# A change to a kernel

A Trainium2 kernel in Tile for eight cores. Each change is traced through the code before it is run; then its result is given, and at the end why.

## The inputs

From the reference program:

~~~python
kernel_name = 'mk_adaln_d1_jaxref_r8_5e3a0b'
~~~

The reference program's inputs, by name, type and shape, before any split over the cores:

~~~text
L0_attn_x: bfloat16 [4, 1024, 128]
L0_attn_W_q: bfloat16 [128, 128]
L0_attn_W_k: bfloat16 [128, 128]
L0_attn_W_v: bfloat16 [128, 128]
L0_attn_W_o: bfloat16 [128, 128]
L0_ffn_sg: bfloat16 [352, 128]
L0_ffn_su: bfloat16 [352, 128]
L0_ffn_sd: bfloat16 [128, 352]
L0_ffn_rg: bfloat16 [7, 352, 128]
L0_ffn_ru: bfloat16 [7, 352, 128]
L0_ffn_rd: bfloat16 [7, 128, 352]
L0_ffn_wr: bfloat16 [7, 128]
L0_ffn_rb: bfloat16 [7]
L0_c: bfloat16 [4, 128]
L0_wmod: bfloat16 [128, 768]
~~~

## The kernel

This version passes the check below.

~~~python
import numpy as np
import ml_dtypes
import concourse.bass as bass
import concourse.tile as tile
from concourse import mybir
BF = mybir.dt.bfloat16
F32 = mybir.dt.float32
I32 = mybir.dt.int32
U32 = mybir.dt.uint32
ALU = mybir.AluOpType
ACT = mybir.ActivationFunctionType
AX = mybir.AxisListType
NT = 22
I_DIM = 352
EPS = 1e-5
def input_shard_spec():
    return {
        "L0_attn_x": (("core_a", "core_b"), None, None),
        "L0_c": (("core_a", "core_b"), None),
    }
def _tables():
    bf = ml_dtypes.bfloat16
    d = 8
    inv = 10000.0 ** (-2.0 * np.arange(4, dtype=np.float64) / d)
    pos = np.arange(1024, dtype=np.float64)
    ang = pos[None, :] * inv[:, None]
    cos = np.cos(ang)
    sin = np.sin(ang)
    ck = np.zeros((128, 1024))
    sk = np.zeros((128, 1024))
    for p in range(128):
        i = (p % 8) // 2
        ck[p] = cos[i]
        sk[p] = -sin[i] if p % 2 == 0 else sin[i]
    ktab = np.concatenate([ck[:, :512], sk[:, :512], ck[:, 512:], sk[:, 512:]], axis=1).astype(bf)
    sc = 1.0 / np.sqrt(8.0)
    qtab = np.zeros((2, 128, 128 + 512 * 2))
    k = np.arange(128)[None, :]
    i = np.arange(128)[:, None] % 64
    for par in range(2):
        qtab[par, :, 0:128] = np.where(k <= 2 * i + par, 0.0, -30000.0)
        for g in range(2):
            sl = slice(512 * g + par, 512 * g + 512, 2)
            qtab[par, :, 128 + 512 * g : 384 + 512 * g] = ck[:, sl] * sc
            qtab[par, :, 384 + 512 * g : 640 + 512 * g] = sk[:, sl] * sc
    qtab = qtab.astype(bf)
    cst = np.zeros((128, 128 + 128 + 16 + 8))
    cst[:, 0:128] = np.eye(128)
    for p in range(128):
        cst[p ^ 1, 128 + p] = 1.0
        cst[p, 256 + (p // 8) % 8] = 1.0
        cst[p, 264 + (p // 8) % 8] = 1.0
    cst[:, 272:280] = np.arange(8)[None, :]
    return ktab, qtab, cst.astype(bf)
def kernel(tc, ins, outs):
    nc = tc.nc
    out = outs[0]
    V, S, G, T = nc.vector, nc.scalar, nc.gpsimd, nc.tensor
    ktab_np, qtab_np, cst_np = _tables()
    ktab_d = nc.inline_tensor(ktab_np, name="ktab")
    qtab_d = nc.inline_tensor(qtab_np, name="qtab")
    cst_d = nc.inline_tensor(cst_np, name="cst")
    x_in = ins["L0_attn_x"]
    with (
        tc.sbuf_pool(name="const", bufs=1) as cp,
        tc.sbuf_pool(name="work", bufs=2) as wp,
        tc.sbuf_pool(name="pp", bufs=8) as pp,
        tc.psum_pool(name="acc", bufs=1) as ap,
        tc.psum_pool(name="aux", bufs=1) as xp,
    ):
        NOSYNC = mybir.DependencyInfo(mybir.DependencyClass.NoSync, mybir.DependencyReason.DATA)
        def after(a, b):
            tc.add_manual_dep(a.ins, b.ins.name, NOSYNC, reason="order")
        flip = [0, None]
        def aux(shape, dt=F32, name="aux"):
            flip[0] ^= 1
            if flip[1] is not None and flip[0]:
                return flip[1].tile(shape, dt, tag="ax", name=name)
            return xp.tile(shape, dt, tag="aux", name=name)
        zz = cp.tile([128, 288], BF, name="zz")
        V.memset(zz[:], 0.0)
        parp = T.snap(T.partition_id() % 2)
        hp_cm = tc.psum_pool(name="hp", bufs=6)
        hp = hp_cm.__enter__()
        def head(shape, dt=F32, name="head"):
            return hp.tile(shape, dt, tag="hp", name=name)
        wmt = head([128, 512], name="warm")
        def warm(n):
            for _ in range(n):
                T.matmul(wmt[:, 0:256], zz[:, 0:128], zz[:, 0:256], start=True, stop=True)
        warm(14)
        xt = cp.tile([128, 2, 2, 2, 128], BF, name="xt")
        xv = x_in[0, :, :].rearrange("(f k p j) d -> f k p j d", f=2, k=2, j=2)
        cst = cp.tile([128, 280], BF, name="cst")
        cT = cp.tile([128, 1], BF, name="cT")
        wmod = cp.tile([128, 768], BF, name="wmod")
        wnat = cp.tile([128, 4, 128], BF, name="wnat")
        ktab = cp.tile([128, 2, 2, 512], BF, name="ktab")
        qtab = cp.tile([128, 1152], BF, name="qtab")
        xq = cp.tile([128, 4, 128], BF, name="xq")
        gT = cp.tile([128, 1, NT * 128], BF, name="gT")
        uT = cp.tile([128, 1, NT * 128], BF, name="uT")
        dnat = cp.tile([128, NT * 128], BF, name="dnat")
        dsc = cp.tile([128, NT * 128], BF, name="dsc")
        dT = cp.tile([128, NT, 128], BF, name="dT")
        usp = cp.tile([128, 12, 128], BF, name="usp")
        wr = cp.tile([16, 128], BF, name="wr")
        rb = cp.tile([128, 8], BF, name="rb")
        epst = cp.tile([128, 1], F32, name="epst")
        V.memset(epst[:], EPS)
        ebase = cp.tile([128, 2], F32, name="ebase")
        G.memset(ebase[:], float(np.e))
        V.memset(wr[:], 0.0)
        V.memset(rb[:], -1e30)
        sp = nc.sync
        S.dma_start(out=cT[:], in_=ins["L0_c"][:, :].rearrange("o d -> d o"))
        S.dma_start(out=wmod[:, 0:256], in_=ins["L0_wmod"][:, 0:256])
        S.preload_act_table_set("natural_log_exp_and_others")
        for k in range(2):
            sp.dma_start(out=xt[:, 0, k, :, :], in_=xv[0, k])
        wn = ["L0_attn_W_q", "L0_attn_W_k", "L0_attn_W_v", "L0_attn_W_o"]
        sp.dma_start(out=cst[:], in_=cst_d[:, :])
        sp.dma_start(out=wnat[:, 1, :], in_=ins[wn[1]][:, :])
        for i in (0, 2):
            sp.dma_start(out=wnat[:, i, :], in_=ins[wn[i]][:, :])
        pid = sp.partition_id()
        par = sp.snap(pid % 2)
        ktv = ktab_d[:, :].rearrange("p (f c t) -> p f c t", f=2, c=2)
        sp.dma_start(out=ktab[:, 0, :, :], in_=ktv[:, 0, :, :])
        sp.dma_start(out=qtab[:, 0:640], in_=qtab_d[bass.ds(par, 1), :, 0:640].squeeze(0))
        sp.dma_start(out=wmod[:, 256:768], in_=ins["L0_wmod"][:, 256:768])
        for k in range(2):
            sp.dma_start(out=xt[:, 1, k, :, :], in_=xv[1, k])
        sp.dma_start(out=ktab[:, 1, :, :], in_=ktv[:, 1, :, :])
        sp.dma_start(out=qtab[:, 640:1152], in_=qtab_d[bass.ds(par, 1), :, 640:1152].squeeze(0))
        sp.dma_start(out=wnat[:, 3, :], in_=ins[wn[3]][:, :])
        xqv = x_in[0, :, :].rearrange("(b p two) d -> two p b d", two=2, p=128)
        sp.dma_start(out=xq[:], in_=xqv[bass.ds(par, 1), :, :, :].squeeze(0))
        sp.dma_start(out=wr[0:7, :], in_=ins["L0_ffn_wr"][:, :])
        sp.dma_start(out=rb[:, 0:7], in_=ins["L0_ffn_rb"][:].unsqueeze(0).to_broadcast([128, 7]))
        sp.dma_start(out=dnat[:, 0:352], in_=ins["L0_ffn_sd"][:, :])
        sp.dma_start(
            out=dnat[:, 352:2816].rearrange("h (e i) -> h e i", e=7),
            in_=ins["L0_ffn_rd"][:, :, :].rearrange("e h i -> h e i"),
        )
        for t, s_, r_ in ((gT, "L0_ffn_sg", "L0_ffn_rg"), (uT, "L0_ffn_su", "L0_ffn_ru")):
            sp.dma_start_transpose(out=t[:, :, 0:352], in_=ins[s_][:, :])
            sp.dma_start_transpose(out=t[:, :, 352:2816], in_=ins[r_][:, :, :].rearrange("e i h -> (e i) h"))
        ident = cst[:, 0:128]
        perm = cst[:, 128:256]
        hmask = cst[:, 256:272]
        iota8 = cst[:, 272:280]
        hmf = cp.tile([128, 16], F32, name="hmf")
        G.tensor_copy(hmf[:], hmask)
        maskd = qtab[:, 0:128]
        sg = cp.tile([128, 3], F32, name="sg")
        sc = cp.tile([128, 2], BF, name="sc")
        S.activation(sg[:, 0:1], cT[:], ACT.Exp, scale=-1.0)
        S.activation(sg[:, 1:2], sg[:, 0:1], ACT.Ln, bias=1.0)
        S.activation(sg[:, 2:3], sg[:, 1:2], ACT.Exp, scale=-1.0)
        V.tensor_tensor(sg[:, 0:1], sg[:, 2:3], cT[:], ALU.mult)
        V.tensor_copy(sc[:, 0:1], sg[:, 0:1])
        V.tensor_tensor(sc[:, 1:2], sg[:, 0:1], sc[:, 0:1], ALU.subtract)
        mod = cp.tile([128, 6], F32, name="mod")
        modc = cp.tile([128, 4], F32, name="modc")
        def mod_part(i0, i1):
            pm = aux([128, 512], name="pm")
            for i in range(i0, i1):
                T.matmul(pm[:, 2 * i : 2 * i + 2], wmod[:, i * 128 : i * 128 + 128], sc[:], start=True, stop=True)
            V.tensor_reduce(mod[:, i0:i1], pm[:, 2 * i0 : 2 * i1].rearrange("p (i t) -> p i t", t=2), AX.X, ALU.add)
        mod_part(0, 2)
        V.tensor_scalar(modc[:, 0:1], mod[:, 1:2], 1.0, None, ALU.add)
        pw = ap.tile([128, 5, 128], BF, tag="acc", name="pw")
        wT = cp.tile([128, 5, 128], BF, name="wT")
        for i, (k, m) in enumerate(((1, ident), (1, perm), (0, ident), (0, perm), (2, ident))):
            T.transpose(pw[:, i, :], wnat[:, k, :], m)
        warm(4)
        S.activation(wT[:, 0:2, :], pw[:, 0:2, :], ACT.Copy)
        S.activation(wT[:, 2:5, :], pw[:, 2:5, :], ACT.Copy)
        hT = cp.tile([128, 1024], BF, name="hT")
        kT = cp.tile([128, 1024], BF, name="kT")
        vau = cp.tile([128, 8, 16, 9], BF, name="vau")
        qm = cp.tile([128, 2, 8, 256], BF, name="qm")
        pz4 = [cp.tile([128, 4, 256], BF, name=f"pz4_{i}") for i in range(3)]
        pz16 = [cp.tile([128, 16, 128], BF, name=f"pz16_{i}") for i in range(2)]
        G.memset(vau[:], 1.0)
        for t in pz4 + pz16:
            G.memset(t[:, :, 0:64], 0.0)
        def front(hf):
            st = wp.tile([128, 4, 6], F32, name="st")
            mv = wp.tile([128, 4, 2], F32, name="mv")
            rs = wp.tile([128, 4], F32, name="rs")
            rr = wp.tile([128, 4], F32, name="rr")
            mr = wp.tile([128, 1], F32, name="mr")
            xh = wp.tile([128, 4, 128], BF, name="xh")
            xf = xt[:, hf, :, :, :].rearrange("p k j d -> p (k j) d")
            for k in range(4):
                V.bn_stats(st[:, k, :], xf[:, k, :])
            for k in range(4):
                V.bn_aggr(mv[:, k, :], st[:, k, :])
            S.activation(rr[:], mv[:, :, 1], ACT.Ln, bias=epst[:, 0:1])
            S.activation(rs[:], rr[:], ACT.Exp, scale=-0.5)
            if hf == 0:
                pts = [head([128, 2, 128], BF, name="pt")[:] for _ in range(2)]
                V.scalar_tensor_tensor(mr[:], mv[:, 3, 0:1], -1.0, rs[:, 3:4], ALU.mult, ALU.mult)
                S.activation(xh[:, 3, :], xf[:, 3, :], ACT.Identity, scale=rs[:, 3:4], bias=mr[:])
            else:
                ptb = aux([128, 4, 128], BF, name="pt")
                pts = [ptb[:, 0:2, :], ptb[:, 2:4, :]]
            for k in range(4):
                if hf or k < 3:
                    V.tensor_scalar(xh[:, k, :], xf[:, k, :], mv[:, k, 0:1], rs[:, k : k + 1], ALU.subtract, ALU.mult)
                T.transpose(pts[k // 2][:, k % 2, :], xh[:, k, :], ident)
            if hf == 0:
                warm(5)
            h0 = hf * 512
            for k in range(2):
                dst = hT[:, h0 + k * 256 : h0 + k * 256 + 256].rearrange("p (t j) -> p j t", j=2)
                if hf == 0 and k == 1:
                    S.activation(dst, pts[k], ACT.Identity, scale=modc[:, 0:1], bias=mod[:, 0:1])
                else:
                    V.tensor_scalar(dst, pts[k], modc[:, 0:1], mod[:, 0:1], ALU.mult, ALU.add)
            yield
            def pair(wi, rhs, tc_, ts_, dst, names, late=False):
                if hf == 0 and not late:
                    pa_ = head([128, 256], name="pk")[:]
                    pb_ = head([128, 256], name="pk")[:]
                else:
                    pb = aux([128, 2, 256], name="pk")
                    pa_, pb_ = pb[:, 0, :], pb[:, 1, :]
                T.matmul(pa_, wT[:, wi, :], rhs, start=True, stop=True)
                T.matmul(pb_, wT[:, wi + 1, :], rhs, start=True, stop=True)
                if hf == 0 and not late:
                    warm(5)
                t1 = wp.tile([128, 256], BF, name=names + "1")
                t2 = wp.tile([128, 256], BF, name=names + "2")
                a_ = V.tensor_tensor(t1[:], pa_, tc_, ALU.mult)
                if hf == 0 and not late:
                    S.activation(t2[:], pb_, ACT.Copy)
                    V.tensor_tensor(t2[:], t2[:], ts_, ALU.mult)
                else:
                    V.tensor_tensor(t2[:], pb_, ts_, ALU.mult)
                V.tensor_tensor(dst, t1[:], t2[:], ALU.add)
                return a_
            def kpart(k):
                c = h0 + k * 256
                tb = ktab[:, hf, :, k * 256 : k * 256 + 256]
                return pair(0, hT[:, c : c + 256], tb[:, 0, :], tb[:, 1, :], kT[:, c : c + 256], "k", late=(k == 1))
            q3 = wp.tile([128, 256], BF, name="q3")
            def qpart():
                o = 128 + 512 * hf
                return pair(2, hT[:, bass.ds(parp + h0, 256, step=2)], qtab[:, o : o + 256], qtab[:, o + 256 : o + 512], q3[:], "q")
            def mask(h):
                if hf == 0 and h == 3:
                    return S.activation(qm[:, hf, h, :], q3[:], ACT.Copy, scale=hmf[:, 3:4])
                return V.tensor_scalar(qm[:, hf, h, :], q3[:], hmask[:, h : h + 1], None, ALU.mult)
            def vpart():
                pv = aux([128, 4, 128], name="pv")
                for k in range(4):
                    T.matmul(pv[:, k, :], hT[:, h0 + k * 128 : h0 + k * 128 + 128], wT[:, 4, :], start=True, stop=True)
                dst = vau[:, hf * 4 : hf * 4 + 4, :, 0:8]
                src = pv[:].rearrange("p k (h d) -> p k h d", d=8)
                if hf == 0:
                    S.activation(dst, src, ACT.Copy)
                else:
                    V.tensor_copy(dst, src)
            if hf == 0:
                kpart(0)
                qpart()
                ms = [mask(h) for h in range(4)]
                vpart()
                for h in range(4, 8):
                    mask(h)
                after(kpart(1), ms[2])
            else:
                qpart()
                yield
                for h0_ in range(0, 8, 4):
                    for h in range(h0_, h0_ + 4):
                        mask(h)
                    yield
                kpart(0)
                yield
                vpart()
                yield
                kpart(1)
                yield
        cnt = {"z4": 0, "z16": 0}
        last_exp = [None]
        last_sc = [None]
        def attention(Q0, W, kts, hooks={}):
            nblk = W // 128
            g, qo = Q0 // 256, Q0 % 256
            acc = ap.tile([128, 512], F32, tag="acc", name="acc")
            jobs = []
            for kt in kts:
                w = W - max(0, 64 * kt - Q0)
                nb = 512 // w
                for h0 in range(0, 8, nb):
                    jobs.append((kt, h0, nb, w))
            def score(job):
                kt, h0, nb, w = job
                scp = big([128, 2, 512], name="scp")
                diag = 64 * kt >= Q0
                rows = [slice(64 * a, 64 * a + 64) for a in range(2)]
                bias = []
                if diag:
                    for a, r in enumerate(rows):
                        bias.append(T.matmul(
                            scp[:, a, 0 : nb * w].rearrange("p (b c) -> p b c", b=nb)[:, :, 0:64],
                            maskd[r, :],
                            cst[r, 64 * a : 64 * a + 64].unsqueeze(1).to_broadcast([64, nb, 64]),
                            start=True, stop=False, skip_group_check=True,
                        ))
                for i in range(nb):
                    for a, r in enumerate(rows):
                        last_sc[0] = T.matmul(
                            scp[:, a, i * w : i * w + w],
                            kT[r, kt * 128 : kt * 128 + 128],
                            qm[r, g, h0 + i, qo + W - w : qo + W],
                            start=not diag, stop=True, skip_group_check=diag,
                        )
                        if diag:
                            after(last_sc[0], bias[a])
                return scp
            nxt = score(jobs[0])
            z0 = T.matmul(acc[:, 0 : nblk * 144], zz[:, 0:128], zz[:, 0 : nblk * 144], start=True, stop=True)
            after(z0, last_sc[0])
            for ji, (kt, h0, nb, w) in enumerate(jobs):
                scp = nxt
                nh = 2 * nb
                c0 = W - w
                odd = c0 % 128 == 64
                pad = 64 if odd else 0
                if odd:
                    if nh == 4:
                        P = pz4[cnt["z4"] % 3]
                        cnt["z4"] += 1
                    else:
                        P = pz16[cnt["z16"] % 2]
                        cnt["z16"] += 1
                else:
                    P = pp.tile([128, nh, w], BF, tag="P", name="P")
                last_exp[0] = S.activation(
                    P[:, :, pad : pad + w].rearrange("p (a b) c -> p a b c", a=2),
                    scp[:, :, 0 : nb * w].rearrange("p a (b c) -> p a b c", b=nb),
                    ACT.Exp,
                )
                if ji + 1 < len(jobs):
                    nxt = score(jobs[ji + 1])
                for h in hooks.get(ji, ()):
                    h()
                cb = c0 - pad
                for i in range(nh):
                    for b in range(nblk):
                        if 128 * b < cb:
                            continue
                        hd = (i // nb) * 8 + h0 + i % nb
                        a0 = b * 144 + hd * 9
                        mm = T.matmul(
                            acc[:, a0 : a0 + 9],
                            P[:, i, 128 * b - cb : 128 * b - cb + 128],
                            vau[:, kt, hd, :],
                            start=False, stop=False, skip_group_check=True,
                        )
                        after(mm, z0)
            return acc
        NEWTON = 1.0 / 16.0
        wrT = cp.tile([128, 8], F32, name="wrT")
        woT = cp.tile([128, 1, 128], BF, name="woT")
        identf = cp.tile([128, 128], F32, name="identf")
        def late_mod():
            mod_part(2, 6)
            G.tensor_copy(identf[:], ident)
            G.tensor_scalar(modc[:, 1:2], mod[:, 4:5], 1.0, NEWTON, ALU.add, ALU.mult)
            gs = cp.tile([128, 2], F32, name="gs")
            gg = cp.tile([128, 2], F32, name="gg")
            gv = mod[:].rearrange("p (a b) -> p a b", b=3)[:, :, 2]
            G.tensor_scalar(gs[:], gv, 0.0, 2.0, ALU.is_ge, ALU.mult)
            G.tensor_scalar(gs[:], gs[:], -1.0, None, ALU.add)
            G.tensor_tensor(gg[:], gs[:], gv, ALU.mult)
            G.tensor_scalar(gg[:], gg[:], 0.25, None, ALU.max)
            G.tensor_tensor(modc[:, 2:4], gg[:], gs[:], ALU.mult)
            wos = cp.tile([128, 128], BF, name="wos")
            V.tensor_scalar(wos[:], wnat[:, 3, :], modc[:, 2:3], None, ALU.mult)
            sp.dma_start_transpose(out=woT[:], in_=wos[:])
            wrb = cp.tile([128, 1, 16], BF, name="wrb")
            sp.dma_start_transpose(out=wrb[:], in_=wr[:])
            G.tensor_copy(wrT[:], wrb[:, 0, 0:8])
            G.memset(usp[:], 0.0)
            for i, (t, o) in enumerate(((2, 96), (5, 64), (8, 32), (13, 96), (16, 64), (19, 32))):
                G.tensor_copy(usp[:, 2 * i, 0:o], uT[:, 0, t * 128 : t * 128 + o])
                G.tensor_copy(usp[:, 2 * i + 1, o:128], uT[:, 0, t * 128 + o : t * 128 + 128])
        def late_d():
            V.tensor_scalar(dsc[:], dnat[:], modc[:, 3:4], None, ALU.mult)
            sp.dma_start_transpose(out=dT[:], in_=dsc[:])
        res = {}
        def chain(u0, acc, nb, late=False):
            bs = range(nb)
            av = acc[:, 0 : nb * 144].rearrange("p (b h e) -> p b h e", b=nb, e=9)
            rec = wp.tile([128, nb, 16], F32, name="rec")
            V.reciprocal(rec[:], av[:, :, :, 8])
            o = wp.tile([128, nb, 16, 8], BF, name="o")
            V.tensor_tensor(o[:], av[:, :, :, 0:8], rec[:].unsqueeze(3).to_broadcast([128, nb, 16, 8]), ALU.mult)
            yield
            po = aux([128, nb, 128], BF, name="po")
            for b in bs:
                T.transpose(po[:, b, :], o[:, b, :, :].rearrange("p h d -> p (h d)"), ident)
            oT = wp.tile([128, nb, 128], BF, name="oT")
            V.tensor_copy(oT[:], po[:])
            pa = aux([128, nb, 128], name="pa")
            for b in bs:
                T.matmul(pa[:, b, :], oT[:, b, :], woT[:, 0, :], start=True, stop=True)
            x1 = wp.tile([128, nb, 128], F32, name="x1", bufs=3)
            V.tensor_tensor(x1[:], pa[:], xq[:, u0 : u0 + nb, :], ALU.add)
            st = wp.tile([128, nb, 6], F32, name="st2")
            mv = wp.tile([128, nb, 2], F32, name="mv2")
            ve = wp.tile([128, nb], F32, name="ve2")
            for b in bs:
                V.bn_stats(st[:, b, :], x1[:, b, :])
            for b in bs:
                V.bn_aggr(mv[:, b, :], st[:, b, :])
            V.tensor_scalar_add(ve[:], mv[:, :, 1], EPS)
            y = wp.tile([128, nb], F32, name="ry")
            t = wp.tile([128, nb], F32, name="rt")
            yi = wp.tile([128, nb], I32, name="ryi")
            V.tensor_scalar(yi[:], ve[:].bitcast(I32), 1, None, ALU.logical_shift_right)
            V.tensor_scalar(y[:].bitcast(I32), yi[:], -1.0, float(0x5F3759DF), ALU.mult, ALU.add)
            for cc in (-3.0, -12.0):
                for b in bs:
                    V.scalar_tensor_tensor(t[:, b : b + 1], y[:, b : b + 1], ve[:, b : b + 1], y[:, b : b + 1], ALU.mult, ALU.mult)
                V.scalar_tensor_tensor(y[:], t[:], cc, y[:], ALU.add, ALU.mult)
            xh = wp.tile([128, nb, 128], F32, name="xh2")
            p2 = aux([128, nb, 128], F32, name="p2")
            for b in bs:
                V.tensor_scalar(xh[:, b, :], x1[:, b, :], mv[:, b, 0:1], y[:, b : b + 1], ALU.subtract, ALU.mult)
                T.transpose(p2[:, b, :], xh[:, b, :], identf[:])
            h2 = wp.tile([128, nb, 128], BF, name="h2", bufs=3)
            h2f = wp.tile([128, nb, 128], F32, name="h2f")
            V.tensor_scalar(h2[:], p2[:], modc[:, 1:2], mod[:, 3:4], ALU.mult, ALU.add)
            if not late:
                V.tensor_scalar(h2f[:], p2[:], modc[:, 1:2], mod[:, 3:4], ALU.mult, ALU.add)
            else:
                S.activation(h2f[:], p2[:], ACT.Identity, scale=modc[:, 1:2], bias=mod[:, 3:4])
            pl = aux([128, nb, 8], name="pl")
            for b in bs:
                T.matmul(pl[:, b, :], h2f[:, b, :], wrT[:], start=True, stop=True)
            lg = wp.tile([128, nb, 8], F32, name="lg")
            V.tensor_tensor(lg[:], pl[:], rb[:].unsqueeze(1).to_broadcast([128, nb, 8]), ALU.add)
            m8 = wp.tile([128, nb, 8], F32, name="m8")
            i8 = wp.tile([128, nb, 8], U32, name="i8")
            for b in bs:
                V.max(m8[:, b, :], lg[:, b, :])
            dl = wp.tile([128, nb], F32, name="dl")
            V.tensor_tensor(dl[:], m8[:, :, 0], m8[:, :, 1], ALU.subtract)
            for b in bs:
                V.max_index(i8[:, b, :], m8[:, b, :], lg[:, b, :])
            idf = wp.tile([128, nb, 2], F32, name="idf")
            V.tensor_copy(idf[:], i8[:, :, 0:2])
            th = wp.tile([128, nb], F32, name="th")
            ws = wp.tile([128, nb, 2], F32, name="ws")
            if not late:
                nd = wp.tile([128, nb], F32, name="nd")
                G.tensor_scalar(nd[:], dl[:], -1.0, None, ALU.mult)
                G.tensor_tensor(th[:], ebase[:, 0:nb], nd[:], ALU.pow)
                V.tensor_scalar_add(dl[:], th[:], 1.0)
                V.reciprocal(ws[:, :, 0], dl[:])
                V.tensor_tensor(ws[:, :, 1], ws[:, :, 0], th[:], ALU.mult)
            else:
                a_ = S.activation(th[:], dl[:], ACT.Tanh, scale=0.5)
                after(a_, last_exp[0])
                V.tensor_scalar(ws[:, :, 0], th[:], 0.5, 0.5, ALU.mult, ALU.add)
                V.tensor_scalar(ws[:, :, 1], th[:], -0.5, 0.5, ALU.mult, ALU.add)
            wa = wp.tile([128, nb, 8], F32, name="wa")
            wb = wp.tile([128, nb, 8], F32, name="wb")
            wt = wp.tile([128, nb, 8], BF, name="wt")
            for b in bs:
                V.tensor_scalar(wa[:, b, :], iota8, idf[:, b, 0:1], ws[:, b, 0:1], ALU.is_equal, ALU.mult)
                V.tensor_scalar(wb[:, b, :], iota8, idf[:, b, 1:2], ws[:, b, 1:2], ALU.is_equal, ALU.mult)
            V.tensor_tensor(wt[:], wa[:], wb[:], ALU.add)
            h2w = wp.tile([128, 7, nb * 128], BF, name="h2w", bufs=3)
            step_e = 4 // nb
            for e0 in range(0, 7, step_e):
                ne = min(step_e, 7 - e0)
                pb = aux([128, step_e, nb, 128], name="pb")
                for e in range(ne):
                    for b in bs:
                        T.matmul(pb[:, e, b, :], wt[:, b, e0 + e : e0 + e + 1].to_broadcast([128, 128]), ident, start=True, stop=True)
                V.tensor_tensor(
                    h2w[:, e0 : e0 + ne, :],
                    pb[:, 0:ne, :, :].rearrange("p e b t -> p e (b t)"),
                    h2[:].rearrange("p b t -> p (b t)").unsqueeze(1).to_broadcast([128, ne, nb * 128]),
                    ALU.mult,
                )
            res[u0] = (x1, h2[:].rearrange("p b t -> p (b t)"), h2w)
            yield
        straddle = {t: i for i, t in enumerate((2, 5, 8, 13, 16, 19))}
        def up(dst, t, u0, n):
            _, h2, h2w = res[u0]
            e = t * 128 // I_DIM
            ps = [(e, uT[:, 0, t * 128 : t * 128 + 128])]
            if t in straddle:
                i = straddle[t]
                ps = [(e, usp[:, 2 * i, :]), (e + 1, usp[:, 2 * i + 1, :])]
            p = None
            for k, (e, w_) in enumerate(ps):
                r = h2 if e == 0 else h2w[:, e - 1, :]
                mm = T.matmul(dst, w_, r, start=(k == 0), stop=(k == len(ps) - 1))
                if p is not None:
                    after(mm, p)
                p = mm
        gub = cp.tile([128, 11, 2, 512], BF, name="gub")
        npre = [0]
        def pre():
            j = npre[0]
            npre[0] += 1
            t_ = big([128, 2, 2, 256], name="gu")
            for i in range(2):
                T.matmul(t_[:, 0, i, :], gT[:, 0, (2 * j + i) * 128 : (2 * j + i) * 128 + 128], res[0][1], start=True, stop=True)
            for i in range(2):
                up(t_[:, 1, i, :], 2 * j + i, 0, 256)
            V.tensor_copy(gub[:, j, :, :], t_[:].rearrange("p g i t -> p g (i t)"))
        def ffn_b():
            acc = ap.tile([128, 512], F32, tag="acc", name="dn")
            z = T.matmul(acc[:, 0:256], zz[:, 0:128], zz[:, 0:256], start=True, stop=True)
            y = wp.tile([128, 256], BF, name="yb")
            j = 0
            while j < 11:
                if j < npre[0]:
                    n = min(2, npre[0] - j)
                    sl = wp.tile([128, 2, 512], BF, name="slb", bufs=4)
                    a_ = S.activation(sl[:, 0:n, :], gub[:, j : j + n, 0, :], ACT.Silu)
                    after(a_, last_exp[0])
                    hm = wp.tile([128, 2, 512], BF, name="hmb", bufs=4)
                    V.tensor_tensor(hm[:, 0:n, :], gub[:, j : j + n, 1, :], sl[:, 0:n, :], ALU.mult)
                else:
                    n = 1
                    pg = fp.tile([128, 2, 256], F32, tag="f", name="pg")
                    pu = fp.tile([128, 2, 256], F32, tag="f", name="pu")
                    for i in range(2):
                        T.matmul(pg[:, i, :], gT[:, 0, (2 * j + i) * 128 : (2 * j + i) * 128 + 128], res[0][1], start=True, stop=True)
                    for i in range(2):
                        up(pu[:, i, :], 2 * j + i, 0, 256)
                    sl = wp.tile([128, 2, 512], BF, name="slb", bufs=4)
                    a_ = S.activation(sl[:, 0, :], pg[:].rearrange("p i t -> p (i t)"), ACT.Silu)
                    after(a_, last_exp[0])
                    hm = wp.tile([128, 2, 512], BF, name="hmb", bufs=4)
                    V.tensor_tensor(hm[:, 0, :], pu[:].rearrange("p i t -> p (i t)"), sl[:, 0, :], ALU.mult)
                for jj in range(n):
                    for i in range(2):
                        for b in range(2):
                            c = i * 256 + b * 128
                            mm = T.matmul(acc[:, b * 128 : b * 128 + 128], hm[:, jj, c : c + 128], dT[:, 2 * (j + jj) + i, :], start=False, stop=False, skip_group_check=True)
                            after(mm, z)
                j += n
                yield
            V.tensor_tensor(y[:], acc[:, 0:256], res[0][0][:].rearrange("p b d -> p (b d)"), ALU.add)
            res["yb"] = y
        def ffn(u):
            x1, h2, h2w = res[u]
            y = wp.tile([128, 128], BF, name="y")
            acc = dp.tile([128, 512], F32, tag="dn", name="dn")
            prev = None
            for ci, t0 in enumerate(range(0, NT, 4)):
                n = min(4, NT - t0)
                pg = fp.tile([128, 4, 128], F32, tag="f", name="pg")
                pu = fp.tile([128, 4, 128], F32, tag="f", name="pu")
                for i in range(n):
                    t = t0 + i
                    T.matmul(pg[:, i, :], gT[:, 0, t * 128 : t * 128 + 128], h2, start=True, stop=True)
                for i in range(n):
                    up(pu[:, i, :], t0 + i, u, 128)
                sl = wp.tile([128, 4, 128], BF, name="sl", bufs=4)
                a_ = S.activation(sl[:, 0:n, :], pg[:, 0:n, :], ACT.Silu)
                after(a_, last_exp[0])
                hm = wp.tile([128, 4, 128], BF, name="hm", bufs=4)
                if ci % 2 == 1:
                    ub = wp.tile([128, 4, 128], BF, name="ub", bufs=3)
                    a_ = S.activation(ub[:, 0:n, :], pu[:, 0:n, :], ACT.Copy)
                    after(a_, last_exp[0])
                    V.tensor_tensor(hm[:, 0:n, :], ub[:, 0:n, :], sl[:, 0:n, :], ALU.mult)
                else:
                    V.tensor_tensor(hm[:, 0:n, :], pu[:, 0:n, :], sl[:, 0:n, :], ALU.mult)
                for i in range(n):
                    t = t0 + i
                    mm = T.matmul(acc[:, 0:128], hm[:, i, :], dT[:, t, :], start=(t == 0), stop=(t == NT - 1))
                    if prev is not None:
                        after(mm, prev)
                    prev = mm
                yield
            V.tensor_tensor(y[:], acc[:, 0:128], x1[:, 0, :], ALU.add)
            res[f"y{u}"] = y
        ov = out[:, :, :].rearrange("b (q p two) d -> q p b two d", q=4, p=128, two=2)
        def send(q, y):
            ev = cp.tile([128, 8, 128], BF, name=f"every{q}")
            with tc.collective(replica_groups=[list(range(8))], shared_outs=[ev[:]], sems=1) as cc:
                (recv,) = cc.sems
                cc.remote_dma_broadcast_einops(ev[:], y, remote_sem=recv, repeat="R p d -> S p R d")
                cc.wait_inc(recv, 16, acquire=[ev[:]])
            nc.sync.dma_start(out=ov[q], in_=ev[:].rearrange("p (b two) d -> p b two d", two=2))
        for _ in front(0):
            pass
        f1 = front(1)
        def step():
            next(f1, None)
        hp_cm.__exit__(None, None, None)
        sc_pool_cm = tc.psum_pool(name="scp", bufs=3, reuse_waits="tile")
        bp = sc_pool_cm.__enter__()
        def big(shape, dt=F32, name="big"):
            return bp.tile(shape, dt, tag="big", name=name)
        accB = attention(0, 256, (0, 2, 3, 1), {0: [step], 2: [late_mod], 4: [step], 6: [step], 7: [step]})
        chB = chain(0, accB, 2)
        next(chB)
        def drain(gen):
            for _ in gen:
                pass
        accA0 = attention(256, 128, range(6), {0: [step], 1: [step, late_d], 2: [lambda: drain(chB)], 6: [step]})
        chA0 = chain(2, accA0, 1)
        next(chA0)
        accA1 = attention(384, 128, range(8), {1: [lambda: drain(chA0)], 2: [pre], 4: [pre], 6: [pre], 8: [pre], 10: [pre], 12: [pre], 14: [pre]})
        sc_pool_cm.__exit__(None, None, None)
        fp_cm = tc.psum_pool(name="fp", bufs=4, reuse_waits="tile")
        fp = fp_cm.__enter__()
        dp_cm = tc.psum_pool(name="dn", bufs=1, reuse_waits="tile")
        ax_cm = tc.psum_pool(name="ax", bufs=1, reuse_waits="tile")
        ax = ax_cm.__enter__()
        dp = dp_cm.__enter__()
        flip[1] = ax
        drain(chain(3, accA1, 1, late=True))
        drain(ffn(2))
        send(2, res["y2"][:])
        drain(ffn_b())
        send(0, res["yb"][:, 0:128])
        send(1, res["yb"][:, 128:256])
        drain(ffn(3))
        send(3, res["y3"][:])
        dp_cm.__exit__(None, None, None)
        ax_cm.__exit__(None, None, None)
        fp_cm.__exit__(None, None, None)
~~~

## The check

Each version is built for the chip and then run in the instruction-level simulator with its race detector on. The run must end, and the outputs must be finite and agree with the reference within bounds. A version can fail by a data race, a semaphore race, a deadlock, NaN or inf, wrong values, a read of memory that it has not written, or a refusal by the build. The simulator fills memory that was never written with NaN and refuses most reads of bytes that still belong to an earlier tile. Tile gives a tile its slot at its first write; tiles of one tag take their slots in the order in which the code first writes them, while other ready work may be reordered; a deadlock over slots is found when the kernel is built.

## Change 1, to the kernel above

~~~diff
--- before.py
+++ after.py
@@ -35,10 +35,10 @@
     ktab = np.concatenate([ck[:, :512], sk[:, :512], ck[:, 512:], sk[:, 512:]], axis=1).astype(bf)
     sc = 1.0 / np.sqrt(8.0)
     qtab = np.zeros((2, 128, 128 + 512 * 2))
-    k = np.arange(128)[None, :]
-    i = np.arange(128)[:, None] % 64
+    k = np.arange(128)[:, None]
+    i = np.arange(64)[None, :]
     for par in range(2):
-        qtab[par, :, 0:128] = np.where(k <= 2 * i + par, 0.0, -30000.0)
+        qtab[par, :, 0:64] = np.where(k <= 2 * i + par, 0.0, -30000.0)
         for g in range(2):
             sl = slice(512 * g + par, 512 * g + 512, 2)
             qtab[par, :, 128 + 512 * g : 384 + 512 * g] = ck[:, sl] * sc
@@ -48,8 +48,7 @@
     cst[:, 0:128] = np.eye(128)
     for p in range(128):
         cst[p ^ 1, 128 + p] = 1.0
-        cst[p, 256 + (p // 8) % 8] = 1.0
-        cst[p, 264 + (p // 8) % 8] = 1.0
+        cst[p, 256 + p // 8] = 1.0
     cst[:, 272:280] = np.arange(8)[None, :]
     return ktab, qtab, cst.astype(bf)
 def kernel(tc, ins, outs):
@@ -152,7 +151,7 @@
         iota8 = cst[:, 272:280]
         hmf = cp.tile([128, 16], F32, name="hmf")
         G.tensor_copy(hmf[:], hmask)
-        maskd = qtab[:, 0:128]
+        maskd = qtab[:, 0:64]
         sg = cp.tile([128, 3], F32, name="sg")
         sc = cp.tile([128, 2], BF, name="sc")
         S.activation(sg[:, 0:1], cT[:], ACT.Exp, scale=-1.0)
@@ -180,7 +179,7 @@
         hT = cp.tile([128, 1024], BF, name="hT")
         kT = cp.tile([128, 1024], BF, name="kT")
         vau = cp.tile([128, 8, 16, 9], BF, name="vau")
-        qm = cp.tile([128, 2, 8, 256], BF, name="qm")
+        qm = cp.tile([128, 2, 16, 256], BF, name="qm")
         pz4 = [cp.tile([128, 4, 256], BF, name=f"pz4_{i}") for i in range(3)]
         pz16 = [cp.tile([128, 16, 128], BF, name=f"pz16_{i}") for i in range(2)]
         G.memset(vau[:], 1.0)
@@ -269,13 +268,13 @@
                 qpart()
                 ms = [mask(h) for h in range(4)]
                 vpart()
-                for h in range(4, 8):
+                for h in range(4, 16):
                     mask(h)
                 after(kpart(1), ms[2])
             else:
                 qpart()
                 yield
-                for h0_ in range(0, 8, 4):
+                for h0_ in range(0, 16, 4):
                     for h in range(h0_, h0_ + 4):
                         mask(h)
                     yield
@@ -296,32 +295,30 @@
             for kt in kts:
                 w = W - max(0, 64 * kt - Q0)
                 nb = 512 // w
-                for h0 in range(0, 8, nb):
+                nh = 2 * nb
+                for h0 in range(0, 16, nh):
                     jobs.append((kt, h0, nb, w))
             def score(job):
                 kt, h0, nb, w = job
                 scp = big([128, 2, 512], name="scp")
                 diag = 64 * kt >= Q0
-                rows = [slice(64 * a, 64 * a + 64) for a in range(2)]
                 bias = []
-                if diag:
-                    for a, r in enumerate(rows):
-                        bias.append(T.matmul(
-                            scp[:, a, 0 : nb * w].rearrange("p (b c) -> p b c", b=nb)[:, :, 0:64],
-                            maskd[r, :],
-                            cst[r, 64 * a : 64 * a + 64].unsqueeze(1).to_broadcast([64, nb, 64]),
-                            start=True, stop=False, skip_group_check=True,
-                        ))
-                for i in range(nb):
-                    for a, r in enumerate(rows):
-                        last_sc[0] = T.matmul(
-                            scp[:, a, i * w : i * w + w],
-                            kT[r, kt * 128 : kt * 128 + 128],
-                            qm[r, g, h0 + i, qo + W - w : qo + W],
-                            start=not diag, stop=True, skip_group_check=diag,
-                        )
-                        if diag:
-                            after(last_sc[0], bias[a])
+                for a in range(2 if diag else 0):
+                    bias.append(T.matmul(
+                        scp[:, a, 0 : nb * w].rearrange("p (b c) -> p b c", b=nb)[:, :, 0:64],
+                        ident,
+                        maskd.unsqueeze(1).to_broadcast([128, nb, 64]),
+                        start=True, stop=False, skip_group_check=True,
+                    ))
+                for i in range(2 * nb):
+                    last_sc[0] = T.matmul(
+                        scp[:, i // nb, (i % nb) * w : (i % nb) * w + w],
+                        kT[:, kt * 128 : kt * 128 + 128],
+                        qm[:, g, h0 + i, qo + W - w : qo + W],
+                        start=not diag, stop=True, skip_group_check=diag,
+                    )
+                    if diag:
+                        after(last_sc[0], bias[i // nb])
                 return scp
             nxt = score(jobs[0])
             z0 = T.matmul(acc[:, 0 : nblk * 144], zz[:, 0:128], zz[:, 0 : nblk * 144], start=True, stop=True)
@@ -355,7 +352,7 @@
                     for b in range(nblk):
                         if 128 * b < cb:
                             continue
-                        hd = (i // nb) * 8 + h0 + i % nb
+                        hd = h0 + i
                         a0 = b * 144 + hd * 9
                         mm = T.matmul(
                             acc[:, a0 : a0 + 9],
@@ -608,7 +605,7 @@
         bp = sc_pool_cm.__enter__()
         def big(shape, dt=F32, name="big"):
             return bp.tile(shape, dt, tag="big", name=name)
-        accB = attention(0, 256, (0, 2, 3, 1), {0: [step], 2: [late_mod], 4: [step], 6: [step], 7: [step]})
+        accB = attention(0, 256, (0, 2, 3, 1), {0: [step], 2: [late_mod], 4: [step], 6: [step], 7: [step], 8: [step], 9: [step]})
         chB = chain(0, accB, 2)
         next(chB)
         def drain(gen):
~~~

### Trace

1. The hunks in order.
- `_tables`: `k` becomes a column of 128, `i` a row of 64, and the mask fills `qtab[par, :, 0:64]`.
- `cst`: columns 256 to 271 hold a one at `256 + p // 8`.
- `maskd` narrows to `qtab[:, 0:64]`.
- `qm` grows from 8 to 16 head slots.
- `front(0)` masks 16 heads, and `front(1)` masks 16 heads in four yields.
- `attention`: `h0` walks 16 in steps of `nh`. The two 64-row matmuls become one 128-row matmul per head, and the bias uses `ident` against a broadcast `maskd`.
- The P·V head index becomes `hd = h0 + i`.
- The `accB` hooks gain `step` at 8 and 9.

2. Mask table. `np.where(k <= 2 * i + par, ...)` with shapes (128,1) and (1,64) gives (128,64), which matches the slice `0:64`. Columns 64 to 127 keep the zeros from `np.zeros`. The q tables still begin at 128. The load `qtab[:, 0:640]` writes all of `maskd` on 128 partitions before any score reads it. Nothing else reads columns 64 to 127.

3. Is the bias transposed correctly? A matmul computes lhsT.T @ rhs. With `ident` as lhsT and `maskd` as rhs, the output at (k, i) is `maskd[k, i]`: key on the partition, query on the column. The old form gave sum over i' of old[i', k] times the identity at (i', i), which is the same value. Query column i of the diagonal block is position 2i+par relative to key 128·kt, since `w` starts at query 64·kt. For kt=2 in `accB`, w=128, and `qo + W - w` = 128 = 64·2. The condition is right.

4. Operand legality of the bias. `maskd.unsqueeze(1).to_broadcast([128, nb, 64])` is a moving operand with nb·64 columns: at nb=8 that is 512, at nb=2 it is 128. The output is `[:, :, 0:64]` of nb blocks of w, so shape [128, nb, 64], inside one 2 KiB bank per `a`. Both inputs are bf16 in SBUF starting at partition 0, and the output is fp32 PSUM.

5. `hmask` columns. p=0..7 sets column 256, p=64 sets 264, and p=127 sets 271. The next line writes 272 to 279 only, so the iota is untouched. `hmf` copies all 16 columns, and `mask(3)` on ScalarE uses `hmf[:, 3:4]`, now rows 24 to 31 only. Each `qm` slot h therefore holds rows 8h to 8h+7 of `q3`, and zeros elsewhere.

6. Does a 128-row contraction yield a single head? `kT[:, kt*128 : +128]` times slot h sums 128 products, 120 of them zero times a finite `kT` value. The remaining eight are head h. `kT` is written on all 128 partitions by `kpart`. The values agree with the 64-row form.

7. Job loop. `accB`, W=256:
- kt=0: w=256, nb=2, nh=4, h0=0,4,8,12.
- kt=2: w=128, nb=4, nh=8, h0=0,8.
- kt=3: w=64, nb=8, nh=16, h0=0.
- kt=1: w=192, nb=2, nh=4, four jobs.

The total is 11, indices 0 to 10, so hooks 8 and 9 exist. The last slot is h0+i = 12+3 = 15, within 16.

8. Head placement. Score i goes to `scp[:, i // nb, (i % nb) * w ...]`. The Exp writes P through "(a b) c", so P row a·nb+b is i. P·V reads `P[:, i]`, uses `vau[:, kt, h0 + i, :]` and writes `acc` at `hd * 9`. For kt=2, h0=8, i=5: bank 1, block 1, P row 5, head 13. All three agree. For kt=1, bank columns reach 2·192=384, below 512. The `nh == 4` test still separates `pz4` from `pz16`: kt=1 gives 4, kt=3 gives 16. `chain` reads heads in `acc` order 0 to 15, as `wo` expects.

9. Accumulation bits. The Trainium skill's PSUM page says a first matmul clears the bits of the whole bank in the quadrants written, and a later matmul without the flag adds where bits are set and overwrites where they are clear. For a diagonal job each bank gets one bias with `start=True`, then nb scores with `start=False`. Columns 0 to 63 of each block add; columns 64 to w-1 overwrite. Could a score slip ahead of its bank's bias? `after(last_sc[0], bias[i // nb])` names exactly the bias of the bank the score writes: at i=nb-1 bias 0, at i=nb bias 1. This edge keeps the order, and TensorE matmuls start and complete in program order. Non-diagonal scores each start and stop on their own columns, with no sum to lose.

10. Did removing row tiles create a collision? The page's hazard is different row tiles in one bank. Every score and bias now spans all 128 rows, so that case is absent. Exp reading `scp` remains a tile dependency.

11. Generator steps for `front(1)`: 1 hT, 2 qpart, 3 to 6 masks 0-3, 4-7, 8-11, 12-15, 7 kpart(0), 8 vpart, 9 kpart(1). `accB` hooks 0, 4, 6, 7, 8, 9 make six steps, so all 16 masks of g=1 are traced before `accA0`, whose first score reads `qm[:, 1, 0..7]`. `accA0` hooks 0, 1, 6 make steps 7, 8, 9.

12. When are the late keys read? In `accA0` kt=0 to 4 take two jobs each, and kt=5 is job 10. Job 8 (kt=4) is scored during ji=7 and reads `kT[:, 512:640]`, written at step 7 in ji=0. `vau` for kt=4 is written in step 8 at ji=1. kt=6 and 7 are read only in `accA1`, after step 9. No read precedes its writer.

13. Slots. The new masks are VectorE work with no PSUM tile. `q3` has two buffers: one per `front` call, and no third is made. The `aux` order is unchanged apart from two later mask steps that allocate nothing. `kpart(1)` in `front(0)` keeps its edge to `ms[2]`, an earlier VectorE instruction, so no cycle appears.

14. Space. `qm` goes from 8 KiB to 16 KiB per partition. The `const` tiles come to about 112 KiB (gub 22, five 5.5 KiB tables, qm 16, the pz tiles 14, the four `every` tiles 8). `pp` is 8·2 KiB = 16, and `work` is about 58. That is about 186 KiB against roughly 208 usable. It fits with more than 20 KiB left.

15. Weighing. No fault was found. The riskiest new access is the 128-row score onto the bias bank, closed by `after(last_sc[0], bias[i // nb])`; next is the `qm` g=1 read in `accA0`, closed by the steps added at hooks 8 and 9. The forecast is a pass.

Verdict before the run: it passes the check (chance of passing: 95 in 100).

### Result

The version passed the check.

## Why change 1 passed

A near version read memory that it had not written, or went out of bounds:

~~~text
concourse.bass_interp.WorkerFailure: Worker process crashed during simulation: 1 (exit code 1), 2 (exit code 1), 3 (exit code 1), 4 (exit code 1), 5 (exit code 1), 6 (exit code 1), 7 (exit code 1), 8 (exit code 1)
Worker 1 raised RuntimeError: Attempt to read data for sbuf tensor qm_214 (id: 34) accessed memory that's uninitialized
(The other workers' errors are in this exception's `raised`, and on stderr.)
~~~

From that version to this one:

~~~diff
--- before.py
+++ after.py
@@ -606,5 +606,5 @@
         def big(shape, dt=F32, name="big"):
             return bp.tile(shape, dt, tag="big", name=name)
-        accB = attention(0, 256, (0, 2, 3, 1), {0: [step], 2: [late_mod], 4: [step], 6: [step], 7: [step], 9: [step]})
+        accB = attention(0, 256, (0, 2, 3, 1), {0: [step], 2: [late_mod], 4: [step], 6: [step], 7: [step], 8: [step], 9: [step]})
         chB = chain(0, accB, 2)
         next(chB)
@@ -612,5 +612,5 @@
             for _ in gen:
                 pass
-        accA0 = attention(256, 128, range(6), {0: [step, step], 1: [step, late_d], 2: [lambda: drain(chB)], 6: [step]})
+        accA0 = attention(256, 128, range(6), {0: [step], 1: [step, late_d], 2: [lambda: drain(chB)], 6: [step]})
         chA0 = chain(2, accA0, 1)
         next(chA0)
~~~

The easiest break was the schedule of the second half's masks. `qm` now has 16 slots per half, and `for h0_ in range(0, 16, 4):` spends four yields on them, so `f1` needs six steps (hT, qpart, four mask groups) before all of `qm[:, 1]` is written. In `attention`, `nxt = score(jobs[ji + 1])` stands before the loop over `hooks`. For `accA0`, kt=0 gives w=128, nb=4, nh=8: job 0 reads heads 0 to 7, and job 1, traced ahead of hook 0, reads heads 8 to 15.

The near version gave `accB` steps at 0, 4, 6, 7 and 9, five in all, so heads 12 to 15 were still unwritten when job 1 of `accA0` was traced. Its extra step in `{0: [step, step]` came after that read. The message names `qm` as uninitialized, and job 1's read of heads 12 to 15 is the only read of `qm` that the near version traces before its writer, so those are the bytes meant. Here `8: [step]` in `accB` supplies the sixth step. The rule is the code's trace order plus the check's refusal of unwritten reads.

The arithmetic also holds: each slot keeps eight nonzero rows through `cst[p, 256 + p // 8] = 1.0`, and `hd = h0 + i` matches the P and bank layout. `after(last_sc[0], bias[i // nb])` keeps each bank's clearing bias ahead of its scores.

The trace in hindsight. Step 11 decided it: six steps in `accB`, so all 16 masks of g=1 precede `accA0`. The recounts agree: 11 jobs in `accB`; nine steps of `f1`, six plus three; 8 to 16 KiB for `qm`; kt=5 as job 10 of `accA0`. Step 11 names only the first score, which reads `qm[:, 1, 0..7]`; it does not say that job 1, reading heads 8 to 15, is traced before hook 0, which is what makes the sixth step necessary. Step 15 put the bias order first and this read second; the near run shows the second was the narrow place. The pass also settles, for the build and simulator, that the tiles fit and that the broadcast mask operand is accepted; the chip was not run.

To carry over. When a change splits a producer generator into more yields, count the steps run before each consumer, and check whether the consumer's look-ahead (here `score(jobs[ji + 1])`) is traced before the hook that advances the producer.
